# A change to a kernel

A Trainium2 kernel in Tile for eight cores. Each change is traced through the code before it is run; then its result is given, and at the end why.

## The inputs

From the reference program:

~~~python
kernel_name = 'mk_xattn_seq_d1_seqx_r2_6139e0'
~~~

The reference program's inputs, by name, type and shape, before any split over the cores:

~~~text
x: bfloat16 [4, 1024, 512]
ctx_1024: bfloat16 [4, 1024, 512]
L0_xattn_qkv_w: bfloat16 [1536, 512]
L0_xattn_sa_out_w: bfloat16 [512, 512]
L0_xattn_sa_out_b: bfloat16 [512]
L0_xattn_r_w1: bfloat16 [128, 512]
L0_xattn_r_b1: bfloat16 [128]
L0_xattn_r_w2: bfloat16 [1, 128]
L0_xattn_r_b2: bfloat16 [1]
L0_xattn_ca_in_w: bfloat16 [1536, 512]
L0_xattn_ca_in_b: bfloat16 [1536]
L0_xattn_ca_out_w: bfloat16 [512, 512]
L0_xattn_ca_out_b: bfloat16 [512]
L0_xattn_ff_w1: bfloat16 [2048, 512]
L0_xattn_ff_b1: bfloat16 [2048]
L0_xattn_ff_w2: bfloat16 [512, 2048]
L0_xattn_ff_b2: bfloat16 [512]
L0_xattn_n1_g: bfloat16 [512]
L0_xattn_n1_b: bfloat16 [512]
L0_xattn_n2_g: bfloat16 [512]
L0_xattn_n2_b: bfloat16 [512]
L0_xattn_n3_g: bfloat16 [512]
L0_xattn_n3_b: bfloat16 [512]
~~~

## The kernel

This version passes the check below. Lines that stand in the diff are not repeated here, as marked.

~~~python
from contextlib import ExitStack
import concourse.bass as bass
import concourse.tile as tile
from concourse import mybir
from concourse.kernels.custom_comms.mesh import tile_mesh_allgather_device
F32 = mybir.dt.float32
BF = mybir.dt.bfloat16
ACTF = mybir.ActivationFunctionType
ALU = mybir.AluOpType
ENG = mybir.EngineType
EPS = 1e-5
P = "L0_xattn_"
def input_shard_spec():
    return {"ctx_1024": (("core_a", "core_b"), None, None)}
class Fillers:
    def __init__(self):
        self.gens = []
        self.tick = 0
    def add(self, gen, front=False):
        ent = [gen, 0]
        if front:
            ent.append(True)
            n = sum(1 for e in self.gens if len(e) > 2)
            self.gens.insert(n, ent)
        else:
            self.gens.append(ent)
        return ent
    def _step(self, ent):
        try:
            d = next(ent[0])
            ent[1] = self.tick + (d or 0)
            return True
        except StopIteration:
            self.gens.remove(ent)
            return False
    def pull(self, n=1):
        for _ in range(n):
            self.tick += 1
            for ent in list(self.gens):
                if ent[1] >= self.tick:
                    continue
                if self._step(ent):
                    break
    def ensure(self, ent):
        while ent in self.gens:
            self.tick += 1
            self._step(ent)
def kernel(tc, ins, outs):
    nc = tc.nc
    out = outs[0]
    x = ins["x"]
    ctx = ins["ctx_1024"]
    W = {k[len(P):]: v for k, v in ins.items() if k.startswith(P)}
    pid = nc.partition_id()
    bidx = pid // 2
    h = pid % 2
    with ExitStack() as es:
        cp = es.enter_context(tc.tile_pool(name="cp", bufs=1))
        wk = es.enter_context(tc.tile_pool(name="wk", bufs=3))
        scp = es.enter_context(tc.tile_pool(name="scp", bufs=3, space=bass.MemoryType.PSUM))
        mmp = es.enter_context(tc.tile_pool(name="mmp", bufs=2, space=bass.MemoryType.PSUM))
        def sc_tile(dt=F32):
# ... lines 63 to 69 stand in the diff
            for j, hh in ((0, h), (1, 1 - h)):
                nc.sync.dma_start(out=xall[:, s0:s1, j, :],
                                  in_=xv[bass.ds(bidx, 1), bass.ds(hh, 1)][0, 0][:, s0:s1, :])
        def wT(name, rows, r0=0, tname=None):
            src = W[name]
# ... lines 75 to 134 stand in the diff
            mv = wk.tile([128, n, 2], F32, name="mv" + name, tag="mv%d" % n)
            for i, s in enumerate(srcs):
                nc.vector.bn_stats(out=st[:, i, :], in_=s)
            for i in range(n):
                nc.vector.bn_aggr(out=mv[:, i, :], in_=st[:, i, :])
            ve = wk.tile([128, n], F32, name="ve" + name, tag="ve%d" % n)
            nc.vector.tensor_scalar(out=ve[:], in0=mv[:, :, 1], scalar1=EPS, scalar2=None, op0=ALU.add)
            rs = wk.tile([128, n], F32, name="rs" + name, tag="rs%d" % n)
            nc.gpsimd.tensor_tensor(out=rs[:], in0=ve[:], in1=mhalf[:, 0:n], op=ALU.pow)
            return mv, rs
        def normalize(dst, src, mv, rs, i):
            nc.vector.tensor_scalar(out=dst, in0=src, scalar1=mv[:, i, 0:1], scalar2=rs[:, i:i + 1],
                                    op0=ALU.subtract, op1=ALU.mult)
        KT = cp.tile([128, 4, 8, 128], BF, name="KT")
        QT = cp.tile([128, 4, 4, 128], BF, name="QT")
        Va = cp.tile([128, 8, 16, 33], BF, name="Va")
        VM = cp.tile([128, 8, 528], BF, name="VM")
        KcT = cp.tile([128, 4, 1024], BF, name="KcT")
        QcT = cp.tile([128, 4, 4, 128], BF, name="QcT")
# ... lines 154 to 177 stand in the diff
                for j in range(2):
                    nc.tensor.transpose(pt[:, (dc * 2 + j) * 128:(dc * 2 + j + 1) * 128],
# ... lines 180 to 186 stand in the diff
                    nc.vector.tensor_scalar(out=xT[:, dc], in0=src, scalar1=g1[:, dc:dc + 1],
                                            scalar2=b1n[:, dc:dc + 1], op0=ALU.mult, op1=ALU.add)
            yield 1
            for op in range(2):
                ps = ps_of()
                for o2 in range(2):
                    oc = 2 * op + o2
                    for dc in range(4):
                        nc.tensor.matmul(ps[:, o2 * 256:o2 * 256 + 256], lhsT=wkT[:, dc, oc * 128:(oc + 1) * 128],
# ... lines 196 to 205 stand in the diff
                for dc in range(4):
                    nc.tensor.matmul(ps[:, oc * 128:oc * 128 + 128], lhsT=wqT[:, dc, oc * 128:(oc + 1) * 128],
                                     rhs=xT[:, dc, 0, :], start=dc == 0, stop=dc == 3)
            nc.vector.tensor_copy(out=QT[:, :, s, :], in_=ps[:, 0:512].rearrange("p (a b) -> p a b", a=4))
            yield 0
            for j in range(2):
                pos = 2 * s + j
                ps = ps_of()
# ... lines 214 to 223 stand in the diff
        usc = cp.tile([128, 4], F32, name="usc")
        def hilo(src, n, name):
            t = cp.tile([128, n, 2, 16], BF, name="hl" + name)
            l = cp.tile([128, n, 16], F32, name="hll" + name)
            nc.vector.tensor_copy(out=t[:, :, 0, :], in_=src)
            nc.vector.tensor_tensor(out=l[:], in0=src, in1=t[:, :, 0, :], op=ALU.subtract)
# ... lines 230 to 236 stand in the diff
                                           op0=ALU.mult, op1=ALU.mult)
            wts = cp.tile([128, 2, 8, 4], BF, name="wts")
            nc.vector.memset(wts[:], 0.0)
            hi = cp.tile([128, 2, 8], BF, name="hi")
            lo = cp.tile([128, 2, 8], F32, name="lo")
            nc.vector.tensor_copy(out=hi[:], in_=rw[:])
            nc.vector.tensor_tensor(out=lo[:], in0=rw[:], in1=hi[:], op=ALU.subtract)
            for b in range(2):
                pr = slice(64 * b, 64 * b + 64)
                nc.vector.tensor_copy(out=wts[pr, :, :, b], in_=hi[pr])
                nc.vector.tensor_copy(out=wts[pr, :, :, 2 + b], in_=lo[pr])
            ps = mm_tile()
            v = ps[:, 0:128].rearrange("p (c t k) -> p c t k", c=4, t=8)
            first = True
            for dc in range(4):
                for t in range(8):
# ... lines 253 to 259 stand in the diff
            nc.vector.tensor_copy(out=xb[:].rearrange("p a b c -> p (a b c)"), in_=ps[:, 0:128])
# ... lines 261 to 268 stand in the diff
            for oc in range(4):
                for dc in range(4):
                    nc.tensor.matmul(ps[:, oc * 32:oc * 32 + 32], lhsT=wkT[:, dc, oc * 128:(oc + 1) * 128],
                                     rhs=xbh[:, dc, :, :], start=dc == 0, stop=dc == 3)
            brs = cp.tile([128, 4, 2, 16], F32, name="brs")
            nc.vector.tensor_copy(out=brs[:].rearrange("p a b c -> p (a b c)"), in_=ps[:, 0:128])
            br = cp.tile([128, 4, 16], F32, name="br")
            nc.vector.tensor_tensor(out=br[:], in0=brs[:, :, 0, :], in1=brs[:, :, 1, :], op=ALU.add)
            brh = hilo(br[:], 4, "b")
            yield 1
            ps = mm_tile()
            for oc in range(4):
                nc.tensor.matmul(ps[:, 0:32], lhsT=rw1T[:, oc, :], rhs=brh[:, oc, :, :], start=oc == 0, stop=oc == 3)
            hds = cp.tile([128, 32], F32, name="hds")
# ... lines 283 to 294 stand in the diff
            nc.vector.scalar_tensor_tensor(out=rr[:], in0=rsb[:, 0:16], scalar=rb2[:], in1=rsb[:, 16:32],
                                           op0=ALU.add, op1=ALU.add)
            nc.vector.tensor_scalar(out=rr[:], in0=rr[:], scalar1=0.0, scalar2=None, op0=ALU.is_gt)
            kt = cp.tile([128, 4, 2], F32, name="kt")
            for b in range(2):
                pr = slice(64 * b, 64 * b + 64)
                nc.vector.tensor_copy(out=kt[pr].rearrange("p a b -> p (a b)"),
                                      in_=rr[pr, :].rearrange("p (t b) -> p t b", b=2)[:, :, b])
            kd = cp.tile([128, 4], F32, name="kd")
            nc.vector.tensor_tensor(out=kd[:], in0=kt[:, :, 1], in1=kt[:, :, 0], op=ALU.subtract)
            nc.vector.tensor_scalar(out=kd[:], in0=kd[:], scalar1=hcol[:], scalar2=None, op0=ALU.mult)
            nc.vector.tensor_tensor(out=kpos[:, :, 0], in0=kt[:, :, 0], in1=kd[:], op=ALU.add)
            nc.vector.tensor_tensor(out=kpos[:, :, 1], in0=kt[:, :, 1], in1=kd[:], op=ALU.subtract)
            nc.vector.tensor_scalar(out=nkeep[:], in0=kpos[:, :, 0], scalar1=-1.0, scalar2=1.0, op0=ALU.mult, op1=ALU.add)
# ... lines 309 to 319 stand in the diff
                    nc.gpsimd.tensor_tensor(out=VS[:, s], in0=VS[:, s], in1=VS[:, s - 1], op=ALU.add)
        def g_U(s):
# ... lines 322 to 328 stand in the diff
            nc.vector.tensor_scalar(out=U[:], in0=ps[:], scalar1=usc[:, s:s + 1], scalar2=None, op0=ALU.mult)
            yield 0
        def g_crossK(oc):
            for half in range(2):
                ps = mm_tile()
# ... lines 334 to 351 stand in the diff
                for i in range(4):
                    pr = slice(32 * i, 32 * i + 32)
                    lhsT = KT[pr, t, pos, :] if phase == 0 else KcT[pr, t, pos * 128:(pos + 1) * 128]
                    q = (QT if phase == 0 else QcT)[pr, t, s, :]
                    o = (i % 2) * 512 + jj * 128
                    nc.tensor.matmul(tiles[i // 2][:, o:o + 128], lhsT=lhsT, rhs=q, start=True, stop=True,
                                     tile_position=(32 * i, 0), skip_group_check=True)
            sc = 512.0 ** -0.5 if phase == 0 else 32.0 ** -0.5
# ... lines 360 to 373 stand in the diff
        U_t = {}
        def pv(phase, s, t, batches):
            accT = mm_tile()
            acc = accT[:, 0:132].rearrange("p (b c) -> p b c", b=4)
            first = True
            n = sum(len(b[0]) for b in batches)
            for i in range(4):
                k = 0
# ... lines 382 to 388 stand in the diff
                        first = False
            if (phase, s) not in attn_t:
                attn_t[phase, s] = wk.tile([128, 512], BF, name="attn", tag="a1", bufs=5)
            attn = attn_t[phase, s]
            den = denall[:, phase, s, 4 * t:4 * t + 4]
            rec = wk.tile([128, 4], F32, name="rec", tag="rec")
            av = attn[:, 128 * t:128 * t + 128].rearrange("p (a b) -> p a b", a=4)
            rb = rec[:].unsqueeze(2).to_broadcast([128, 4, 32])
            if phase == 0:
                nc.vector.tensor_scalar(out=den, in0=acc[:, :, 32], scalar1=nkeep[:, s:s + 1], scalar2=None, op0=ALU.add)
                nc.vector.reciprocal(out=rec[:], in_=den)
                nc.vector.tensor_scalar(out=rec[:], in0=rec[:], scalar1=kpos[:, s, 0:1], scalar2=None, op0=ALU.mult)
                tmp = wk.tile([128, 4, 32], F32, name="tmpa", tag="tmpa")
                nc.vector.tensor_tensor(out=tmp[:], in0=acc[:, :, 0:32], in1=rb, op=ALU.mult)
                nc.gpsimd.tensor_tensor(out=av, in0=tmp[:],
                                        in1=U_t[s][:, 128 * t:128 * t + 128].rearrange("p (a b) -> p a b", a=4), op=ALU.add)
            else:
                nc.vector.tensor_copy(out=den, in_=acc[:, :, 32])
                nc.vector.reciprocal(out=rec[:], in_=den)
                nc.vector.tensor_tensor(out=av, in0=acc[:, :, 0:32], in1=rb, op=ALU.mult)
        def transp4(src, g=None, b=None):
# ... lines 410 to 416 stand in the diff
                for dc in range(4):
                    nc.vector.tensor_scalar(out=o[:, dc, :], in0=pt[:, dc * 128:dc * 128 + 128],
                                            scalar1=g[:, dc:dc + 1], scalar2=b[:, dc:dc + 1], op0=ALU.mult, op1=ALU.add)
            return o
        def proj_res(phase, s, aT, w):
            ps = mm_tile()
# ... lines 423 to 440 stand in the diff
            for oc in range(4):
                for dc in range(4):
                    nc.tensor.matmul(ps[:, oc * 128:oc * 128 + 128], lhsT=cqT[:, dc, oc * 128:(oc + 1) * 128],
                                     rhs=yT[:, dc, :], start=dc == 0, stop=dc == 3)
            nc.vector.tensor_tensor(out=QcT[:, :, s, :], in0=ps[:].rearrange("p (a b) -> p a b", a=4),
                                    in1=cibf[:, 0:4].unsqueeze(2).to_broadcast([128, 4, 128]), op=ALU.add)
            yield 0
        ov = out.rearrange("b (s j p) d -> b s p j d", j=2, p=128)
        def g_chain1(s, last):
# ... lines 450 to 460 stand in the diff
                    fc = 4 * fq + f
                    for dc in range(4):
                        nc.tensor.matmul(ps[:, f * 128:f * 128 + 128], lhsT=f1T[:, dc, fc * 128:(fc + 1) * 128],
                                         rhs=yT[:, dc, :], start=dc == 0, stop=dc == 3)
                for f in range(4):
                    fc = 4 * fq + f
                    if last and f % 2:
                        nc.scalar.activation(out=hT[:, fc, :], in_=ps[:, f * 128:f * 128 + 128], func=ACTF.Relu,
                                             bias=fb1[:, fc:fc + 1])
                    else:
                        nc.vector.tensor_scalar(out=hT[:, fc, :], in0=ps[:, f * 128:f * 128 + 128],
                                                scalar1=fb1[:, fc:fc + 1], scalar2=0.0, op0=ALU.add, op1=ALU.max)
                yield 0
            for lo, hi in ((0, 8), (8, 16)) if not last else ((0, 16),):
                ps = mm_tile()
                for fc in range(lo, hi):
                    nc.tensor.matmul(ps[:], lhsT=hT[:, fc, :], rhs=f2T[:, fc, :], start=fc == lo, stop=fc == hi - 1)
                if hi < 16:
                    nc.vector.tensor_tensor(out=res[:, s, :], in0=ps[:], in1=res[:, s, :], op=ALU.add)
                    yield 0
            ofin = wk.tile([128, 512], BF, name="ofin", tag="a1", bufs=5)
            nc.vector.tensor_tensor(out=ofin[:], in0=ps[:], in1=res[:, s, :], op=ALU.add)
            every = wk.tile([128, 8, 512], BF, name="every", tag="big8", bufs=2)
            tile_mesh_allgather_device(tc, every[:], ofin[:], "R p f -> S p R f", replica_groups=[list(range(8))])
            for b in range(4):
# ... lines 486 to 508 stand in the diff
        chains0 = {}
        def flush_pv():
            phase, s, t, bs = pend.pop(0)
            if phase == 0 and t == 0:
# ... lines 513 to 521 stand in the diff
            if t == 3:
                if phase == 0:
                    chains0[s] = F.add(g_chain0(s), front=True)
                else:
                    F.add(g_chain1(s, s == 3), front=True)
        for gi, (phase, s, t) in enumerate(groups):
            if phase == 0 and t == 0 and s:
                F.ensure(projs[s])
            if phase == 1:
                if t == 0:
                    while any(p[0] == 0 and p[1] <= s for p in pend):
                        flush_pv()
                    F.ensure(chains0[s])
# ... lines 535 to 540 stand in the diff
                F.ensure(crossV)
            poss = list(range(2 * s + 2)) if phase == 0 else list(range(8))
            chunks = [poss[i:i + 4] for i in range(0, len(poss), 4)]
            bs = []
            for ci, ch in enumerate(chunks):
                bs.append(batch(phase, s, t, ch))
                if ci == 0:
                    lag = 3 if gi < 4 else 1
                    k = 0
                    while len(pend) >= lag and k < 2:
                        flush_pv()
                        k += 1
                F.pull(1)
            if phase == 1 or s < 2:
                F.pull(1)
            pend.append((phase, s, t, bs))
        while pend:
            flush_pv()
        while F.gens:
            F.pull(1)
~~~

## The check

Each version is built for the chip and then run in the instruction-level simulator with its race detector on. The run must end, and the outputs must be finite and agree with the reference within bounds. A version can fail by a data race, a semaphore race, a deadlock, NaN or inf, wrong values, a read of memory that it has not written, or a refusal by the build. The simulator fills memory that was never written with NaN and refuses most reads of bytes that still belong to an earlier tile. Tile gives a tile its slot at its first write; tiles of one tag take their slots in the order in which the code first writes them, while other ready work may be reordered; a deadlock over slots is found when the kernel is built.

## Change 1, to the kernel above

~~~diff
--- before.py
+++ after.py
@@ -63,7 +63,7 @@
             return scp.tile([128, 1024 if dt == F32 else 2048], dt, tag="sc", name="sc")
         def mm_tile(dt=F32):
             return mmp.tile([128, 512 if dt == F32 else 1024], dt, tag="mm", name="mm")
-        es.enter_context(tc.manual_schedule(engines={ENG.PE, ENG.Activation, ENG.SP}))
+        es.enter_context(tc.manual_schedule(engines={ENG.PE, ENG.Activation, ENG.SP, ENG.DVE, ENG.Pool}))
         xall = wk.tile([128, 4, 2, 512], BF, name="xall", tag="big8", bufs=2)
         xv = x.rearrange("b (s j p) d -> b j p s d", j=2, p=128)
         def load_x(s0, s1):
@@ -75,60 +75,80 @@
             t = cp.tile([128, src.shape[1] // 128, rows], BF, name=tname or name)
             nc.sync.dma_start_transpose(out=t[:], in_=src[r0:r0 + rows, :])
             return t
+        prow = cp.tile([64, 128], BF, name="prow")
+        ROWS = [("n1_g", 4), ("n1_b", 4), ("r_b1", 1), ("r_w2", 1), ("n2_g", 4), ("n2_b", 4), ("n3_g", 4),
+                ("n3_b", 4), ("ca_in_b", 12), ("ff_b1", 16)]
+        col = {}
+        o = 0
+        for name, n in ROWS:
+            src = W[name] if name != "r_w2" else W[name][0]
+            nc.scalar.dma_start(out=prow[o:o + n, :], in_=src.rearrange("(c p) -> c p", p=128))
+            col[name] = (o, n)
+            o += n
+        NP = o
+        rb2b = cp.tile([128, 1], BF, name="rb2b")
+        nc.scalar.dma_start(out=rb2b[:], in_=W["r_b2"][0:1].partition_broadcast(128))
+        def brow(name, lo, n):
+            t = cp.tile([128, n], BF, name=name + "_b%d" % lo)
+            nc.sync.dma_start(out=t[:], in_=W[name][lo:lo + n].partition_broadcast(128))
+            return t
         load_x(0, 1)
         wkT = wT("qkv_w", 512, 512, "wkT")
         wqT = wT("qkv_w", 512, 0, "wqT")
+        wvT = wT("qkv_w", 512, 1024, "wvT")
+        load_x(1, 2)
         x0 = wk.tile([128, 8, 512], BF, name="x0", tag="big8", bufs=2)
-        nc.sync.dma_start(out=x0[:], in_=x[0].rearrange("(t p) d -> p t d", p=128))
-        load_x(1, 4)
-        wvT = wT("qkv_w", 512, 1024, "wvT")
+        x0v = x[0].rearrange("(t p) d -> p t d", p=128)
+        for q in range(2):
+            nc.sync.dma_start(out=x0[:, 4 * q:4 * q + 4, :], in_=x0v[:, 4 * q:4 * q + 4, :])
+        load_x(2, 4)
         rw1T = wT("r_w1", 128)
         ctxT = cp.tile([128, 4, 1024], BF, name="ctxT")
         nc.sync.dma_start_transpose(out=ctxT[:], in_=ctx[0])
         cvT = wT("ca_in_w", 512, 1024, "cvT")
+        sob = brow("sa_out_b", 0, 512)
         soT = wT("sa_out_w", 512)
+        cob = brow("ca_out_b", 0, 512)
+        coT = wT("ca_out_w", 512)
         ckT = wT("ca_in_w", 512, 512, "ckT")
         cqT = wT("ca_in_w", 512, 0, "cqT")
-        coT = wT("ca_out_w", 512)
+        fb2 = brow("ff_b2", 0, 512)
         f1T = wT("ff_w1", 2048)
         f2T = wT("ff_w2", 512)
-        def colb(eng, name, n):
-            tb = cp.tile([128, n], BF, name=name + "_cb")
-            eng.dma_start(out=tb[:], in_=W[name].rearrange("(c p) -> p c", p=128))
-            return tb
-        def cast(tb, n, name):
-            t = cp.tile([128, n], F32, name=name)
-            nc.vector.tensor_copy(out=t[:], in_=tb[:])
-            return t
-        g1b, b1b = colb(nc.scalar, "n1_g", 4), colb(nc.scalar, "n1_b", 4)
-        rb1b = colb(nc.scalar, "r_b1", 1)
-        rw2b = cp.tile([128, 1], BF, name="rw2b")
-        nc.scalar.dma_start(out=rw2b[:], in_=W["r_w2"].rearrange("a b -> b a"))
-        rb2b = cp.tile([128, 1], BF, name="rb2b")
-        nc.scalar.dma_start(out=rb2b[:], in_=W["r_b2"][0:1].partition_broadcast(128))
-        ones = cp.tile([128, 128], BF, name="ones")
+        ones = cp.tile([128, 512], BF, name="ones")
         nc.vector.memset(ones[:], 1.0)
         mhalf = cp.tile([128, 8], F32, name="mhalf")
         nc.vector.memset(mhalf[:], -0.5)
+        hc = cp.tile([128, 2], F32, name="hc")
+        nc.vector.memset(hc[:, 0:1], 0.0)
+        nc.vector.memset(hc[:, 1:2], 1.0)
         ident = cp.tile([128, 128], BF, name="ident")
-        nc.gpsimd.affine_select(out=ident[:], in_=ones[:], pattern=[[1, 128]], compare_op=ALU.is_equal,
+        nc.gpsimd.affine_select(out=ident[:], in_=ones[:, 0:128], pattern=[[1, 128]], compare_op=ALU.is_equal,
                                 fill=0.0, base=0, channel_multiplier=-1)
         msk = cp.tile([128, 2, 128], BF, name="msk")
-        nc.gpsimd.affine_select(out=msk[:, 0, :], in_=ones[:], pattern=[[1, 128]], compare_op=ALU.is_ge,
+        nc.gpsimd.affine_select(out=msk[:, 0, :], in_=ones[:, 0:128], pattern=[[1, 128]], compare_op=ALU.is_ge,
                                 fill=0.0, base=0, channel_multiplier=-1)
         ii = cp.tile([128, 4], F32, name="ii")
         nc.gpsimd.iota(ii[:], pattern=[[256, 4]], base=1, channel_multiplier=1, allow_small_or_imprecise_dtypes=True)
-        hc = cp.tile([128, 2], F32, name="hc")
-        nc.vector.memset(hc[:, 0:1], 0.0)
-        nc.vector.memset(hc[:, 1:2], 1.0)
         hcol = cp.tile([128, 1], F32, name="hcol")
         nc.vector.tensor_copy(out=hcol[:], in_=hc[:, bass.ds(h, 1)])
-        nc.vector.tensor_scalar(out=msk[:, 1, :], in0=ones[:], scalar1=hcol[:], scalar2=None, op0=ALU.mult)
+        nc.vector.tensor_scalar(out=msk[:, 1, :], in0=ones[:, 0:128], scalar1=hcol[:], scalar2=None, op0=ALU.mult)
         rowinv = cp.tile([128, 4], F32, name="rowinv")
         nc.vector.scalar_tensor_tensor(out=rowinv[:], in0=hcol[:].to_broadcast([128, 4]), scalar=128.0, in1=ii[:],
                                        op0=ALU.mult, op1=ALU.add)
         nc.vector.reciprocal(out=rowinv[:], in_=rowinv[:])
-        g1, b1n = cast(g1b, 4, "g1"), cast(b1b, 4, "b1n")
+        warm = sc_tile()
+        for i in range(8):
+            nc.tensor.matmul(warm[:, 0:512], lhsT=ones[:, 0:128], rhs=ones[:], start=True, stop=True)
+        par = cp.tile([128, NP], F32, name="par")
+        pp = mm_tile(BF)
+        nc.tensor.transpose(pp[:, 0:NP], prow[0:NP, :], ident[0:NP, 0:NP])
+        nc.vector.tensor_copy(out=par[:], in_=pp[:, 0:NP])
+        def pc(name):
+            return par[:, col[name][0]:col[name][0] + col[name][1]]
+        g1, b1n, rb1, rw2 = pc("n1_g"), pc("n1_b"), pc("r_b1"), pc("r_w2")
+        g2, b2n, g3, b3n = pc("n2_g"), pc("n2_b"), pc("n3_g"), pc("n3_b")
+        cibf, fb1 = pc("ca_in_b"), pc("ff_b1")
         def ln_stats(srcs, name):
             n = len(srcs)
             st = wk.tile([128, n, 6], F32, name="st" + name, tag="st%d" % n)
@@ -154,24 +174,48 @@
         Vc = cp.tile([128, 8, 16, 33], BF, name="Vc")
         res = cp.tile([128, 4, 512], F32, name="res")
         denall = cp.tile([128, 2, 4, 16], F32, name="denall")
-        xns = []
-        def ln1(s):
+        nc.gpsimd.memset(Va[:, :, :, 32:33], 1.0)
+        def evac(eng, dst, src):
+            if eng == 0:
+                nc.vector.tensor_copy(out=dst, in_=src)
+            else:
+                nc.scalar.copy(out=dst, in_=src)
+        xns = {}
+        def g_ln1(s):
             mv, rs = ln_stats([xall[:, s, j, :] for j in range(2)], "l1%d" % s)
-            xn = wk.tile([128, 2, 512], BF, name="xn", tag="xn", bufs=3)
+            yield 2
+            if s % 2 == 0:
+                xns[s // 2] = wk.tile([128, 2, 2, 512], BF, name="xn", tag="w4", bufs=2)
+            xn = xns[s // 2]
             for j in range(2):
-                normalize(xn[:, j, :], xall[:, s, j, :], mv, rs, j)
-            xns.append(xn)
-        ln1(0)
-        mv0, rs0 = ln_stats([x0[:, i, :] for i in range(8)], "r")
-        nc.gpsimd.memset(Va[:, :, :, 32:33], 1.0)
-        for s in range(1, 4):
-            ln1(s)
-        def brow(name, lo, n):
-            t = cp.tile([128, n], BF, name=name + "_b%d" % lo)
-            nc.gpsimd.dma_start(out=t[:], in_=W[name][lo:lo + n].partition_broadcast(128))
-            return t
+                normalize(xn[:, s % 2, j, :], xall[:, s, j, :], mv, rs, j)
+            yield 1
+        rst = {}
+        def g_rstats():
+            st = cp.tile([128, 4, 6], F32, name="rst")
+            mv0 = cp.tile([128, 8, 2], F32, name="mv0")
+            sq = cp.tile([128, 2, 4], F32, name="rsq")
+            for i in range(4):
+                junk = wk.tile([128, 512], BF, name="junk", tag="a1", bufs=5)
+                nc.scalar.activation(out=junk[:], in_=x0[:, i, :], func=ACTF.Copy, accum_out=sq[:, 0, i:i + 1])
+                junk2 = wk.tile([128, 512], BF, name="junk", tag="a1", bufs=5)
+                nc.scalar.activation(out=junk2[:], in_=x0[:, i, :], func=ACTF.Square, accum_out=sq[:, 1, i:i + 1])
+                nc.vector.bn_stats(out=st[:, i, :], in_=x0[:, 4 + i, :])
+                nc.vector.bn_aggr(out=mv0[:, 4 + i, :], in_=st[:, i, :])
+                yield 0
+            nc.vector.tensor_scalar(out=sq[:], in0=sq[:], scalar1=1.0 / 512, scalar2=None, op0=ALU.mult)
+            nc.vector.tensor_copy(out=mv0[:, 0:4, 0], in_=sq[:, 0, :])
+            m2 = cp.tile([128, 4], F32, name="m2")
+            nc.vector.tensor_tensor(out=m2[:], in0=sq[:, 0, :], in1=sq[:, 0, :], op=ALU.mult)
+            nc.vector.tensor_tensor(out=mv0[:, 0:4, 1], in0=sq[:, 1, :], in1=m2[:], op=ALU.subtract)
+            ve = cp.tile([128, 8], F32, name="ve0")
+            nc.vector.tensor_scalar(out=ve[:], in0=mv0[:, :, 1], scalar1=EPS, scalar2=None, op0=ALU.add)
+            rs0 = cp.tile([128, 8], F32, name="rs0")
+            nc.gpsimd.tensor_tensor(out=rs0[:], in0=ve[:], in1=mhalf[:], op=ALU.pow)
+            rst["mv"], rst["rs"] = mv0, rs0
+            yield 2
         def g_proj(s, ps_of):
-            xn = xns[s]
+            xn = xns[s // 2][:, s % 2]
             xT = wk.tile([128, 4, 2, 128], BF, name="xT", tag="xT", bufs=2)
             pt = ps_of(BF)
             for dc in range(4):
@@ -180,7 +224,7 @@
                                         xn[:, j, dc * 128:(dc + 1) * 128], ident[:])
             for dc in range(4):
                 src = pt[:, dc * 256:(dc + 1) * 256].rearrange("p (a b) -> p a b", a=2)
-                if dc % 2 and s < 2:
+                if dc % 2:
                     nc.scalar.activation(out=xT[:, dc], in_=src, func=ACTF.Identity, scale=g1[:, dc:dc + 1],
                                          bias=b1n[:, dc:dc + 1])
                 else:
@@ -196,10 +240,7 @@
                                          rhs=xT[:, dc], start=dc == 0, stop=dc == 3)
                 dst = KT[:, 2 * op:2 * op + 2, 2 * s:2 * s + 2, :].rearrange("p a b c -> p a (b c)")
                 src = ps[:, 0:512].rearrange("p (a b) -> p a b", a=2)
-                if s == 0:
-                    nc.scalar.copy(out=dst, in_=src)
-                else:
-                    nc.vector.tensor_copy(out=dst, in_=src)
+                evac(1 if op else 0, dst, src)
                 yield 0
             ps = ps_of()
             for oc in range(4):
@@ -214,10 +255,7 @@
                 for dc in range(4):
                     nc.tensor.matmul(ps[:, 0:512], lhsT=xT[:, dc, j, :], rhs=wvT[:, dc, :], start=dc == 0, stop=dc == 3)
                 src = ps[:, 0:512].rearrange("p (a b) -> p a b", a=16)
-                if s == 0:
-                    nc.scalar.copy(out=Va[:, pos, :, 0:32], in_=src)
-                else:
-                    nc.vector.tensor_copy(out=Va[:, pos, :, 0:32], in_=src)
+                evac(1 - j, Va[:, pos, :, 0:32], src)
                 yield 0
         kpos = cp.tile([128, 4, 2], F32, name="kpos")
         nkeep = cp.tile([128, 4], F32, name="nkeep")
@@ -230,7 +268,9 @@
             nc.vector.tensor_copy(out=t[:, :, 1, :], in_=l[:])
             return t
         def g_router():
-            rb1, rw2, rb2 = cast(rb1b, 1, "rb1"), cast(rw2b, 1, "rw2"), cast(rb2b, 1, "rb2")
+            mv0, rs0 = rst["mv"], rst["rs"]
+            rb2 = cp.tile([128, 1], F32, name="rb2")
+            nc.vector.tensor_copy(out=rb2[:], in_=rb2b[:])
             rw = cp.tile([128, 2, 8], F32, name="rw")
             nc.vector.tensor_scalar(out=rw[:, 0, :], in0=rs0[:], scalar1=1.0 / 64, scalar2=None, op0=ALU.mult)
             nc.vector.scalar_tensor_tensor(out=rw[:, 1, :], in0=rw[:, 0, :], scalar=-1.0, in1=mv0[:, :, 0],
@@ -253,7 +293,7 @@
                     nc.tensor.matmul(v[:, dc, t, :], lhsT=x0[:, t, dc * 128:(dc + 1) * 128], rhs=wts[:, 0, t, :],
                                      start=first, stop=False, skip_group_check=True)
                     first = False
-                nc.tensor.matmul(ps[:, dc * 32:dc * 32 + 32], lhsT=ones[:],
+                nc.tensor.matmul(ps[:, dc * 32:dc * 32 + 32], lhsT=ones[:, 0:128],
                                  rhs=wts[:, 1].rearrange("p a b -> p (a b)"),
                                  start=False, stop=True, skip_group_check=True)
             xb = cp.tile([128, 4, 8, 4], F32, name="xb")
@@ -261,8 +301,8 @@
             xbs = cp.tile([128, 4, 8, 2], F32, name="xbs")
             nc.vector.tensor_tensor(out=xbs[:], in0=xb[:, :, :, 0:2], in1=xb[:, :, :, 2:4], op=ALU.add)
             xbf = xbs[:].rearrange("p a b c -> p a (b c)")
-            nc.vector.tensor_tensor(out=xbf, in0=xbf, in1=g1[:].unsqueeze(2).to_broadcast([128, 4, 16]), op=ALU.mult)
-            nc.vector.tensor_tensor(out=xbf, in0=xbf, in1=b1n[:].unsqueeze(2).to_broadcast([128, 4, 16]), op=ALU.add)
+            nc.vector.tensor_tensor(out=xbf, in0=xbf, in1=g1.unsqueeze(2).to_broadcast([128, 4, 16]), op=ALU.mult)
+            nc.vector.tensor_tensor(out=xbf, in0=xbf, in1=b1n.unsqueeze(2).to_broadcast([128, 4, 16]), op=ALU.add)
             xbh = hilo(xbf, 4, "x")
             yield 1
             ps = mm_tile()
@@ -283,12 +323,12 @@
             nc.vector.tensor_copy(out=hds[:], in_=ps[:, 0:32])
             hd = cp.tile([128, 1, 16], F32, name="hd")
             nc.vector.tensor_tensor(out=hd[:, 0, :], in0=hds[:, 0:16], in1=hds[:, 16:32], op=ALU.add)
-            nc.vector.tensor_scalar(out=hd[:, 0, :], in0=hd[:, 0, :], scalar1=rb1[:], scalar2=0.0, op0=ALU.add, op1=ALU.max)
-            nc.vector.tensor_scalar(out=hd[:, 0, :], in0=hd[:, 0, :], scalar1=rw2[:], scalar2=None, op0=ALU.mult)
+            nc.vector.tensor_scalar(out=hd[:, 0, :], in0=hd[:, 0, :], scalar1=rb1, scalar2=0.0, op0=ALU.add, op1=ALU.max)
+            nc.vector.tensor_scalar(out=hd[:, 0, :], in0=hd[:, 0, :], scalar1=rw2, scalar2=None, op0=ALU.mult)
             hdh = hilo(hd[:], 1, "h")
             yield 1
             ps = mm_tile()
-            nc.tensor.matmul(ps[:, 0:32], lhsT=ones[:], rhs=hdh[:, 0, :, :], start=True, stop=True)
+            nc.tensor.matmul(ps[:, 0:32], lhsT=ones[:, 0:128], rhs=hdh[:, 0, :, :], start=True, stop=True)
             rsb = cp.tile([128, 32], F32, name="rsb")
             nc.vector.tensor_copy(out=rsb[:], in_=ps[:, 0:32])
             rr = cp.tile([128, 16], F32, name="rr")
@@ -309,11 +349,16 @@
             nc.vector.tensor_tensor(out=usc[:], in0=nkeep[:], in1=rowinv[:], op=ALU.mult)
             yield 0
         VS = cp.tile([128, 3, 16, 32], BF, name="VS")
+        VMh = {}
         def mask_V(s):
             for j in range(2):
                 pos = 2 * s + j
                 nc.vector.tensor_scalar(out=VM[:, pos, :], in0=Va[:, pos].rearrange("p a b -> p (a b)"),
                                         scalar1=kpos[:, s, j:j + 1], scalar2=None, op0=ALU.mult)
+            t = wk.tile([128, 528], BF, name="VMh", tag="VMh", bufs=2)
+            nc.vector.tensor_scalar(out=t[:], in0=VM[:, 2 * s + 1, :], scalar1=hcol[:], scalar2=None, op0=ALU.mult)
+            VMh[s] = t
+            nc.gpsimd.tensor_tensor(out=res[:, s, :], in0=xall[:, s, 0, :], in1=sob[:], op=ALU.add)
             if s < 3:
                 nc.gpsimd.tensor_tensor(out=VS[:, s], in0=Va[:, 2 * s, :, 0:32], in1=Va[:, 2 * s + 1, :, 0:32], op=ALU.add)
                 if s:
@@ -322,7 +367,7 @@
             ps = mm_tile()
             nc.tensor.matmul(ps[:], lhsT=msk[:, 0, :], rhs=Va[:, 2 * s, :, 0:32], start=True, stop=False)
             if s:
-                nc.tensor.matmul(ps[:], lhsT=ones[:], rhs=VS[:, s - 1], start=False, stop=False)
+                nc.tensor.matmul(ps[:], lhsT=ones[:, 0:128], rhs=VS[:, s - 1], start=False, stop=False)
             nc.tensor.matmul(ps[:], lhsT=msk[:, 1, :], rhs=Va[:, 2 * s + 1, :, 0:32], start=False, stop=True)
             U = wk.tile([128, 512], BF, name="U", tag="U", bufs=2)
             U_t[s] = U
@@ -334,18 +379,29 @@
                 for dc in range(4):
                     nc.tensor.matmul(ps[:], lhsT=ckT[:, dc, oc * 128:(oc + 1) * 128],
                                      rhs=ctxT[:, dc, 512 * half:512 * half + 512], start=dc == 0, stop=dc == 3)
-                nc.vector.tensor_scalar(out=KcT[:, oc, 512 * half:512 * half + 512], in0=ps[:],
-                                        scalar1=cibf[:, 4 + oc:5 + oc], scalar2=None, op0=ALU.add)
+                dst, bk = KcT[:, oc, 512 * half:512 * half + 512], cibf[:, 4 + oc:5 + oc]
+                if half:
+                    nc.scalar.activation(out=dst, in_=ps[:], func=ACTF.Identity, bias=bk)
+                else:
+                    nc.vector.tensor_scalar(out=dst, in0=ps[:], scalar1=bk, scalar2=None, op0=ALU.add)
                 yield 0
+        cobv = cp.tile([128, 512], F32, name="cobv")
         def g_crossV():
             for k in range(8):
                 ps = mm_tile()
                 for dc in range(4):
                     nc.tensor.matmul(ps[:], lhsT=ctxT[:, dc, k * 128:(k + 1) * 128], rhs=cvT[:, dc, :],
                                      start=dc == 0, stop=dc == 3)
-                nc.vector.tensor_tensor(out=Vc[:, k, :, 0:32], in0=ps[:].rearrange("p (a b) -> p a b", a=16),
-                                        in1=bvb[:].rearrange("p (a b) -> p a b", a=16), op=ALU.add)
+                evac(k % 2, Vc[:, k, :, 0:32], ps[:].rearrange("p (a b) -> p a b", a=16))
                 yield 0
+        def g_cobv():
+            bvc = cp.tile([128, 4, 128], BF, name="bvc")
+            nc.vector.tensor_copy(out=bvc[:], in_=cibf[:, 8:12].unsqueeze(2).to_broadcast([128, 4, 128]))
+            ps = mm_tile()
+            for t in range(4):
+                nc.tensor.matmul(ps[:], lhsT=bvc[:, t, :], rhs=coT[:, t, :], start=t == 0, stop=t == 3)
+            nc.vector.tensor_tensor(out=cobv[:], in0=ps[:], in1=cob[:], op=ALU.add)
+            yield 0
         def batch(phase, s, t, poss):
             tiles = [sc_tile(), sc_tile()]
             for jj, pos in enumerate(poss):
@@ -360,14 +416,14 @@
             n = len(poss) * 128
             pts = []
             for i in range(2):
-                pt = wk.tile([128, 2, 4, 128], BF, name="pt", tag="pt", bufs=8)
+                pt = wk.tile([128, 2, 4, 128], BF, name="pt", tag="pt", bufs=9)
                 nc.scalar.activation(out=pt[:, :, 0:len(poss), :].rearrange("p a b c -> p a (b c)"),
                                      in_=tiles[i][:].rearrange("p (a b) -> p a b", a=2)[:, :, 0:n],
                                      func=ACTF.Exp, scale=sc)
                 if phase == 0 and poss[-1] == 2 * s + 1:
-                    w = pt[:, :, len(poss) - 2:len(poss), :]
-                    nc.vector.tensor_tensor(out=w, in0=w, in1=msk[:].unsqueeze(1).to_broadcast([128, 2, 2, 128]),
-                                            op=ALU.mult)
+                    w = pt[:, :, len(poss) - 2, :]
+                    nc.gpsimd.affine_select(out=w, in_=w, pattern=[[0, 2], [1, 128]], compare_op=ALU.is_ge,
+                                            fill=0.0, base=0, channel_multiplier=-1)
                 pts.append(pt)
             return poss, pts
         attn_t = {}
@@ -382,7 +438,12 @@
                 for poss, pts in batches:
                     for jj, pos in enumerate(poss):
                         hd_ = 4 * t + i
-                        rhs = VM[:, pos, hd_ * 33:hd_ * 33 + 33] if phase == 0 else Vc[:, pos, hd_, :]
+                        if phase:
+                            rhs = Vc[:, pos, hd_, :]
+                        elif pos == 2 * s + 1:
+                            rhs = VMh[s][:, hd_ * 33:hd_ * 33 + 33]
+                        else:
+                            rhs = VM[:, pos, hd_ * 33:hd_ * 33 + 33]
                         k += 1
                         nc.tensor.matmul(acc[:, i, :], lhsT=pts[i // 2][:, i % 2, jj, :], rhs=rhs,
                                          start=first, stop=k == n, skip_group_check=True)
@@ -410,7 +471,7 @@
             pt = mm_tile(BF)
             for dc in range(4):
                 nc.tensor.transpose(pt[:, dc * 128:dc * 128 + 128], src[:, dc * 128:dc * 128 + 128], ident[:])
-            o = wk.tile([128, 4, 128], BF, name="tr", tag="tr", bufs=4)
+            o = wk.tile([128, 4, 128], BF, name="tr", tag="tr", bufs=3)
             if g is None:
                 nc.vector.tensor_copy(out=o[:].rearrange("p a b -> p (a b)"), in_=pt[:, 0:512])
             else:
@@ -423,18 +484,22 @@
             for t in range(4):
                 nc.tensor.matmul(ps[:], lhsT=aT[:, t, :], rhs=w[:, t, :], start=t == 0, stop=t == 3)
             nc.vector.tensor_tensor(out=res[:, s, :], in0=ps[:], in1=res[:, s, :], op=ALU.add)
-        def lnorm(s, name, bias):
-            mv, rs = ln_stats([res[:, s, :]], name)
+        def ln_a(s, name):
+            return ln_stats([res[:, s, :]], name)
+        def ln_b(s, mvrs, bias):
             y = wk.tile([128, 512], BF, name="y", tag="a1", bufs=5)
-            normalize(y[:], res[:, s, :], mv, rs, 0)
+            normalize(y[:], res[:, s, :], mvrs[0], mvrs[1], 0)
             nc.gpsimd.tensor_tensor(out=res[:, s, :], in0=res[:, s, :], in1=bias[:], op=ALU.add)
             return y
         def g_chain0(s):
             aT = transp4(attn_t[0, s])
             yield 1
             proj_res(0, s, aT, soT)
-            y = lnorm(s, "l2", cob)
-            yield 3
+            mvrs = ln_a(s, "l2")
+            yield 1
+            F.ensure(cobv_e)
+            y = ln_b(s, mvrs, cobv)
+            yield 1
             yT = transp4(y, g2, b2n)
             yield 1
             ps = mm_tile()
@@ -450,11 +515,13 @@
             aT = transp4(attn_t[1, s])
             yield 1
             proj_res(1, s, aT, coT)
-            y = lnorm(s, "l3", fb2)
-            yield 3
+            mvrs = ln_a(s, "l3")
+            yield 1
+            y = ln_b(s, mvrs, fb2)
+            yield 1
             yT = transp4(y, g3, b3n)
             yield 1
-            hT = wk.tile([128, 16, 128], BF, name="hT", tag="hT", bufs=2)
+            hT = wk.tile([128, 16, 128], BF, name="hT", tag="w4", bufs=2)
             for fq in range(4):
                 ps = sc_tile() if last and fq % 2 else mm_tile()
                 for f in range(4):
@@ -486,23 +553,21 @@
                 nc.sync.dma_start(out=ov[b, s], in_=every[:, 2 * b:2 * b + 2, :])
             yield 0
         F = Fillers()
+        F.ensure(F.add(g_ln1(0)))
         p0 = F.add(g_proj(0, sc_tile))
         F.ensure(p0)
-        router = F.add(g_router())
-        projs = [None] + [F.add(g_proj(s, mm_tile)) for s in range(1, 4)]
-        g2b, b2b = colb(nc.gpsimd, "n2_g", 4), colb(nc.gpsimd, "n2_b", 4)
-        g3b, b3b = colb(nc.gpsimd, "n3_g", 4), colb(nc.gpsimd, "n3_b", 4)
-        cib = colb(nc.gpsimd, "ca_in_b", 12)
-        fb1b = colb(nc.gpsimd, "ff_b1", 16)
-        sob = brow("sa_out_b", 0, 512)
-        cob = brow("ca_out_b", 0, 512)
-        fb2 = brow("ff_b2", 0, 512)
-        bvb = brow("ca_in_b", 1024, 512)
         nc.gpsimd.memset(Vc[:, :, :, 32:33], 1.0)
-        for s in range(4):
-            nc.gpsimd.tensor_tensor(out=res[:, s, :], in0=xall[:, s, 0, :], in1=sob[:], op=ALU.add)
-        g2, b2n, g3, b3n = cast(g2b, 4, "g2"), cast(b2b, 4, "b2n"), cast(g3b, 4, "g3"), cast(b3b, 4, "b3n")
-        cibf, fb1 = cast(cib, 12, "cibf"), cast(fb1b, 16, "fb1f")
+        cobv_e = None
+        lns = [None, F.add(g_ln1(1))]
+        rs_ = F.add(g_rstats())
+        lns += [F.add(g_ln1(2)), F.add(g_ln1(3))]
+        def g_seq(pre, mk):
+            for e in pre:
+                F.ensure(e)
+            yield from mk()
+        projs = [None, F.add(g_seq([lns[1]], lambda: g_proj(1, mm_tile)))]
+        router = F.add(g_seq([rs_], g_router))
+        projs += [F.add(g_seq([lns[s]], lambda s=s: g_proj(s, mm_tile))) for s in (2, 3)]
         groups = [(0, s, t) for s in range(4) for t in range(4)] + [(1, s, t) for s in range(4) for t in range(4)]
         pend = []
         crossV = crossK = None
@@ -513,9 +578,6 @@
                 F.ensure(router)
                 if s:
                     F.ensure(projs[s])
-                if s == 0:
-                    for ss in range(4):
-                        pass
                 mask_V(s)
                 F.ensure(F.add(g_U(s), front=True))
             pv(phase, s, t, bs)
@@ -535,6 +597,7 @@
                 if s == 0:
                     F.ensure(crossK[t])
             if gi == 4:
+                cobv_e = F.add(g_cobv())
                 crossV = F.add(g_crossV())
                 crossK = [F.add(g_crossK(oc)) for oc in range(4)]
             if phase == 1 and s == 0 and t == 0:
~~~

### Trace

1. The hunks in order.
 - Schedule: DVE and Pool join `manual_schedule`.
 - Loads: `prow` [64,128] replaces the column loads; `brow` moves to sync; x loads are split; `ones` widens to 512.
 - `warm` matmuls go to an `sc` slot; `par` comes from a PE transpose in an `mm` slot.
 - `g_ln1` and `g_rstats` become generators; `xn` moves to tag `w4` (bufs 2), junk tiles to `a1`.
 - Evacuations are split between DVE and ACT.
 - The router takes `rst`, `par` slices and `ones[:, 0:128]`.
 - `mask_V` adds `VMh` and the `res` seed.
 - `g_crossV` drops the V bias; `g_cobv` adds it back.
 - `batch`: Pool `affine_select`, `pt` bufs 9. `pv`: `VMh`. `tr` bufs 3.
 - `lnorm` is split; `hT` moves to `w4`. The driver gains `g_seq`, `lns`, `rs_` and `cobv_e`.

2. Schedule. With every compute engine in code order, a cycle needs a tag whose live tiles, counted in code order, exceed its bufs, because the missing release would then come later in the code. Steps 7 to 9 count these.

3. `prow` and `par`. Rows are 4+4+1+1+4+4+4+4+12+16 = 54, so `NP` = 54 ≤ 64. `W["r_w2"][0]` gives [128], then [1,128]. The transpose reads `prow[0:54, :]` only, against `ident[0:54, 0:54]`, into bf16 `pp[:, 0:54]`; unwritten rows 54 to 63 are never read. The Trainium skill's PSUM page says a 2-byte transpose writes pairs of slots and that an odd count spoils the trailing half-word. Here the count is 54, even, at unit step from the tile's start, so each element lands at its address. Column `o+c` of `par` holds element c*128+p, which matches the removed "(c p) -> p c". `ident` is written by Pool earlier in the code. The new AP names are used as `g1[:, dc:dc + 1]`, `g1.unsqueeze(2)` and `scalar1=rb1`, all valid on an AP. Closed.

4. Removed names. `cast` and `colb` served `g1`, `b1n`, `rb1`, `rw2`, `rb2`, `g2` to `b3n`, `cibf` and `fb1`; all are redefined, `rb2` inside the router. `bvb` had one user, `g_crossV`, now rewritten. `lnorm` has no caller left. `fb2`, `sob` and `cob` come from `brow` in the opening code. `warm` reads only memset `ones` and writes one 512-column fp32 bank; nobody reads it.

5. Generator order: can a tile be read before its writer is issued? `F.ensure(F.add(g_ln1(0)))` precedes `p0`, so `xns[0]` exists. Pulls afterwards: tick 1 lns1 statistics (resumes at 4), ticks 2 and 3 rstats, 4 lns1 normalize, 5 and 6 rstats, 7 the rstats tail, 8 lns2, 9 lns3, 11 lns2 normalize (`xns[1]` created), then lns3. lns3 uses `xns[1]` only after lns2, because lns2 stands first and is ready first. If ensures intervene, `projs[2]` begins with `F.ensure(lns[2])`, ahead of `projs[3]`. The router runs behind `g_seq([rs_], ...)`, so `rst["mv"]` is set. Can `_step` remove an entry twice? A nested `ensure` is always followed by a yield in the same step, so `pull` breaks there instead of walking its stale copy.

6. `cobv_e`: may chain0(0) reach `F.ensure(cobv_e)` while it is None? With lag 3, gi=3 flushes only (0,0,0). At gi=4 the assignment comes before `batch`; the flushes there are (0,0,1) and (0,0,2). Group (0,0,3) is flushed at gi=5, and only then is chain0(0) added. The closure sees the new value, so `cobv` is written before `ln_b` reads it. Closed.

7. `pt`. At gi=3 groups 0 to 3 hold 8 tiles before the first flush, leaving 6; gi=4 reaches 8 again. A two-chunk group adds 2 to the previous group's 4, giving 6 before flushing. Nine slots suffice.

8. `xns[0]` and `xns[1]` take two slots and are read last by `projs[1]` and `projs[3]`, ensured at gi=4 and gi=12. `hT` first appears in phase 1. A chain1 lasts about 14 ticks against 12 pulls per s, and front entries are served first in, first out, so at most two chains overlap: two `hT`. `tr`: each chain holds one at a time (`aT` is consumed before `yT` is made), so two or at most three. `a1`: the junk tiles have no reader; later there is one `attn` being built, one tile per chain and one `ofin`, within 5.

9. `mv2` and `rs2` are held across `yield 2` by lns2 and lns3, within 3; `mv1` by two chains, within 3. `xT`: projs1's only nonzero delay skips one tick, so two projections at most hold one. No `mm` tile is held over a yield. `big8`: `xall` is last read in `mask_V(3)` and `x0` by the router, both before the first `every`. No cycle appears.

10. Masking. `w` is [128,2,128], pattern `[[0, 2], [1, 128]]` with multiplier -1: element j of partition p is kept where j-p ≥ 0, the same test that built `msk[:, 0, :]`. Pool touches SBUF only, as the Trainium skill's GPSIMD page requires. Index `len(poss)-2` is pos 2s for s=0 ([0,1]), s=1 ([0..3]), s=2 ([4,5]) and s=3 ([4..7]). The old factor for pos 2s+1 was `hcol`, now multiplied into `VMh`, whose column 32 also scales the denominator. `VMh[s]` is written before `pv(0,s,0)` and last used by t=3, before `mask_V(s+1)`: two slots suffice.

11. `res`. The seed moves to `mask_V(s)`, which precedes every `pv(0,s,t)` and so `proj_res(0,s)`. Bias: weights sum to one after `rec`, so the V bias adds bv to attn, and the projection adds `coT`·bv. `bvc[p,t,:]` = `cibf[p,8+t]` = bv[128t+p] meets `coT[:, t, :]` in the same chunking. Adding it in ln_b, after `normalize`, changes nothing between the statistics and the next `proj_res(1,s)` but the residual, which is where the phase-1 output bias belongs before ln3. Values agree.

12. Router statistics. Tiles 0 to 3 get mean = sum/512 and variance = E[x²]−mean²; tiles 4 to 7 keep bn_stats. All 8 columns of both `mv0` fields are written before `ve` reads them. ScalarE computes in fp32 with an accumulator output, as the skill's ScalarE pages say. A block at the `is_gt` threshold could flip by rounding; that is a small exposure.

13. Space, in bytes. `cp`: weights and ctx 74752, brows 3072, constants 2342, K/Q/V/res group 58624, router and statistics about 3750, `VS` 3072, `cobv`+`bvc` 3072, about 148700. `wk`: big8 16384, pt 18432, w4 8192, a1 5120, xT 4096, tr 3072, VMh 2112, U 2048, tmpa 1536, small about 960, about 61950. The total of about 210650, with padding about 210850, is under about 208 KiB. Against the passing code: about +8780 (pt, VMh, cobv, bvc, ones, par, prow, router statistics) and −9850 (xn/hT merge 6144, tr, bvb, casts, ln8 tags), slightly smaller. It fits.

14. Weighing. No fault was met. The riskiest new access is `cobv` in `ln_b`, closed by `F.ensure(cobv_e)` with the assignment at gi=4. Residual doubt lies in the helper collective under fixed DVE and Pool order, whose body is not printed, and in the router threshold. The forecast is a pass.

Verdict before the run: it passes the check (chance of passing: 82 in 100).

### Result

The version passed the check.

## Why change 1 passed

A near version read memory that it had not written, or went out of bounds:

~~~text
concourse.bass_interp.WorkerFailure: Worker process crashed during simulation: 1 (exit code 1), 2 (exit code 1), 3 (exit code 1), 4 (exit code 1), 5 (exit code 1), 6 (exit code 1), 7 (exit code 1), 8 (exit code 1)
Worker 1 raised RuntimeError: Attempt to read data for sbuf tensor cobv_214 (id: 47) accessed memory that's uninitialized
(The other workers' errors are in this exception's `raised`, and on stderr.)
~~~

From that version to this one:

~~~diff
--- before.py
+++ after.py
@@ -109,8 +109,8 @@
         sob = brow("sa_out_b", 0, 512)
         soT = wT("sa_out_w", 512)
+        cob = brow("ca_out_b", 0, 512)
+        coT = wT("ca_out_w", 512)
         ckT = wT("ca_in_w", 512, 512, "ckT")
-        cob = brow("ca_out_b", 0, 512)
         cqT = wT("ca_in_w", 512, 0, "cqT")
-        coT = wT("ca_out_w", 512)
         fb2 = brow("ff_b2", 0, 512)
         f1T = wT("ff_w1", 2048)
@@ -395,4 +395,5 @@
                 evac(k % 2, Vc[:, k, :, 0:32], ps[:].rearrange("p (a b) -> p a b", a=16))
                 yield 0
+        def g_cobv():
             bvc = cp.tile([128, 4, 128], BF, name="bvc")
             nc.vector.tensor_copy(out=bvc[:], in_=cibf[:, 8:12].unsqueeze(2).to_broadcast([128, 4, 128]))
@@ -497,4 +498,5 @@
             mvrs = ln_a(s, "l2")
             yield 1
+            F.ensure(cobv_e)
             y = ln_b(s, mvrs, cobv)
             yield 1
@@ -556,4 +558,5 @@
         F.ensure(p0)
         nc.gpsimd.memset(Vc[:, :, :, 32:33], 1.0)
+        cobv_e = None
         lns = [None, F.add(g_ln1(1))]
         rs_ = F.add(g_rstats())
@@ -595,4 +598,5 @@
                     F.ensure(crossK[t])
             if gi == 4:
+                cobv_e = F.add(g_cobv())
                 crossV = F.add(g_crossV())
                 crossK = [F.add(g_crossK(oc)) for oc in range(4)]
~~~

The likeliest break was the read of `cobv` in `ln_b`, where `res[:, s, :]` takes `bias[:]`. Its only writer is the `tensor_tensor` with `out=cobv[:]` in `g_cobv`, a generator that runs when pulled. In code order that write must be issued before chain 0 issues its read. `F.ensure(cobv_e)` in `g_chain0` forces this: it steps the entry until it has left `F.gens`. The assignment `cobv_e = F.add(g_cobv())` at `gi == 4` comes before `chains0[0]` is added, which needs group (0,0,3) flushed at gi 5.

The near version had no `g_cobv`, `cobv_e` or `F.ensure(cobv_e)`; the `bvc`/`cobv` lines followed the loop of `g_crossV`. That generator yields eight times before them, while chain 0 is added with `front=True`, so chain 0 could read first. The message names it: "sbuf tensor cobv_214 (id: 47) accessed memory that's uninitialized". The rule comes from the code and the message: a read issued before its writer has no producer to wait for. Moving `cob` and `coT` earlier in the sync loads goes with the earlier use; that the move alone affects correctness is not run.

On a chip. No chip run of this version is shown, and a pass in the simulator leaves that open.

The trace in hindsight. The forecast was right; step 6 decided it, and step 14 named the same access and line. Step 9's "mv1 by two chains, within 3" holds under step 8's two-chain count.

One false detail, in step 5: "7 the rstats tail, 8 lns2, 9 lns3, 11 lns2 normalize". Ticks 1 to 6 recount correctly, but only those six pulls run before gi 3, two in each of gi 0 to 2. At gi 3 the flush of (0,0,0) comes before the next pull and calls `F.ensure(router)`, which runs the rstats tail and then the whole router before lns2 starts. The conclusion stands, because lns2 still comes before lns3.

Step 8's chain overlap rests on an estimate of ticks, and step 13's total on "about"; the pass shows that the slots and the space suffice, and settles the router threshold on these inputs and the unseen collective helper.

To carry over. When a value is produced inside a lazily pulled generator, check that every reader forces that generator to finish first or is sure to come after it in code order, and that any handle it forces is assigned before the reader can run.
